# A change to a kernel

A Trainium2 kernel in Tile for eight cores. Each change is traced through the code before it is run; then its result is given, and at the end why.

## The inputs

From the reference program:

~~~python
kernel_name = 'mk_seq_postln_d1_jaxref_r4_8d1ddb'
~~~

The reference program's inputs, by name, type and shape, before any split over the cores:

~~~text
L0_attn_x: bfloat16 [4, 1024, 512]
L0_attn_Wq: bfloat16 [512, 1024]
L0_attn_Wk: bfloat16 [512, 256]
L0_attn_Wv: bfloat16 [512, 256]
L0_attn_Wo: bfloat16 [1024, 512]
L0_attn_lambda_q1: bfloat16 [32]
L0_attn_lambda_k1: bfloat16 [32]
L0_attn_lambda_q2: bfloat16 [32]
L0_attn_lambda_k2: bfloat16 [32]
L0_attn_gn_w: bfloat16 [1024]
L0_attn_gn_b: bfloat16 [1024]
L0_ffn_W_up: bfloat16 [2048, 512]
L0_ffn_W_gate: bfloat16 [2048, 512]
L0_ffn_W_down: bfloat16 [512, 2048]
~~~

## The kernel

This version passes the check below.

~~~python
import math
import ml_dtypes
import numpy as np
import concourse.bass as bass
import concourse.tile as tile
from concourse import mybir
BF = mybir.dt.bfloat16
F32 = mybir.dt.float32
I32 = mybir.dt.int32
ACT = mybir.ActivationFunctionType
ALU = mybir.AluOpType
AX = mybir.AxisListType
ENG = mybir.EngineType
GROUP = [list(range(8))]
T = 1024
SCALE = 1.0 / math.sqrt(32.0)
RL_LO = 1e-30
RL_HI = 1e20
def input_shard_spec():
    j = ("core_b", "hbm")
    r = ("core_a", "core_b", "hbm")
    return {
        "L0_attn_Wq": (None, j),
        "L0_attn_Wk": (None, j),
        "L0_attn_Wv": (None, j),
        "L0_attn_gn_w": (j,),
        "L0_attn_gn_b": (j,),
        "L0_ffn_W_up": (r, None),
        "L0_ffn_W_gate": (r, None),
        "L0_ffn_W_down": (None, r),
    }
def _tables():
    d = np.arange(128) % 32
    inv = 1.0 / 10000.0 ** ((d // 2) * 2 / 32.0)
    ang = inv[:, None] * np.arange(T)[None, :]
    cossin = np.concatenate([np.cos(ang), np.sin(ang)], axis=1)
    rot = np.zeros((128, 128), np.float32)
    for p in range(0, 128, 2):
        rot[p + 1, p] = -1.0
        rot[p, p + 1] = 1.0
    ident = np.eye(128, dtype=np.float32)
    blk = np.kron(np.eye(2), np.ones((64, 64))).astype(np.float32) / 64.0
    bf = ml_dtypes.bfloat16
    return cossin.astype(bf), np.concatenate([rot, ident], axis=1).astype(bf), blk
class Slots:
    def tile(self, *a, **k):
        return self.pool.tile(*a, **k)
class Two:
    def __init__(self, pool):
        self.pool, self.order, self.held = pool, ["m0", "m1"], set()
        self.used, self.step = {}, 0
    def free(self):
        for t in self.order:
            if t not in self.held:
                return t, self.used.get(t) == self.step
        return None, True
    def tile(self, shape, dtype, tag=None, name=None, hold=False):
        t, _ = self.free()
        self.order.remove(t)
        self.order.append(t)
        self.used[t] = self.step
        if hold:
            self.held.add(t)
        tile = self.pool.tile(shape, dtype, tag=t, name=name)
        self.last = t
        return tile
    def close(self, t):
        self.held.discard(t)
        self.used[t] = self.step
def kernel(tc, ins, outs):
    nc = tc.nc
    x = ins["L0_attn_x"]
    out = outs[0]
    cossin_np, rotid_np, blk_np = _tables()
    cs_d = nc.inline_tensor(cossin_np, name="cs_tab")
    ri_d = nc.inline_tensor(rotid_np, name="ri_tab")
    bo_d = nc.inline_tensor(blk_np, name="bo_tab")
    with (
        tc.tile_pool(name="const", bufs=1) as cp,
        tc.tile_pool(name="big", bufs=5) as bp,
        tc.tile_pool(name="work", bufs=2) as wp,
        tc.tile_pool(name="psM", bufs=1, space=bass.MemoryType.PSUM) as psM_,
        tc.manual_schedule(engines={ENG.PE, ENG.Activation, ENG.Pool, ENG.DVE}),
    ):
        pid = nc.sync.partition_id()
        psS = Slots()
        psM = Two(psM_)
        xt = [bp.tile([128, 8, 512], BF, tag="big", name=f"x{b}") for b in range(2)]
        xsrc = [x[bass.ds((pid // 4) * 2 + b, 1), :, :].rearrange("o (n p) d -> p (o n) d", p=128) for b in range(2)]
        cs_src = cs_d[:, :].rearrange("p (c t) -> p c t", c=2)
        rotid = cp.tile([128, 256], BF, name="rotid")
        rot = rotid[:, 0:128]
        ident = rotid[:, 128:256]
        wk1 = cp.tile([128, 4, 64], BF, name="wk1")
        wq = cp.tile([128, 4, 256], BF, name="wq")
        wv = cp.tile([128, 4, 64], BF, name="wv")
        cs = cp.tile([128, 2, T], BF, name="cs")
        wnat = bp.tile([128, 4, 1024], BF, tag="big", name="wnat")
        wu_n = wnat[:, 0, :].rearrange("p (n d) -> p n d", n=2)
        wg_n = wnat[:, 1, :].rearrange("p (n d) -> p n d", n=2)
        wd_n = wnat[:, 2, :].rearrange("p (n d) -> p n d", n=4)
        lam4 = cp.tile([128, 4, 32], BF, name="lam4")
        gnwb = cp.tile([128, 2, 2], BF, name="gnwb")
        bones = cp.tile([128, 128], F32, name="bones")
        wo = cp.tile([128, 8, 512], BF, name="wo")
        xres = cp.tile([128, 4, 512], BF, name="xres")
        nc.scalar.dma_start(out=rotid[:], in_=ri_d[:, :])
        nc.scalar.dma_start(out=wk1[:], in_=ins["L0_attn_Wk"][:, :].rearrange("(k p) f -> p k f", p=128))
        nc.scalar.dma_start(out=wq[:], in_=ins["L0_attn_Wq"][:, :].rearrange("(k p) f -> p k f", p=128))
        def load_x(b, n0):
            for n in range(n0, n0 + 4, 2):
                nc.sync.dma_start(out=xt[b][:, n : n + 2, :], in_=xsrc[b][:, n : n + 2, :])
        load_x(0, 0)
        nc.sync.dma_start(out=cs[:, :, 0:512], in_=cs_src[:, :, 0:512])
        nc.sync.dma_start(out=wv[:], in_=ins["L0_attn_Wv"][:, :].rearrange("(k p) f -> p k f", p=128))
        load_x(0, 4)
        nc.sync.dma_start(out=cs[:, :, 512:T], in_=cs_src[:, :, 512:T])
        for n, k in enumerate(("q1", "k1", "q2", "k2")):
            nc.sync.dma_start(out=lam4[:, n, :], in_=ins["L0_attn_lambda_" + k][None, :].to_broadcast([128, 32]))
        nc.sync.dma_start(out=wu_n, in_=ins["L0_ffn_W_up"][:, :].rearrange("(n p) d -> p n d", p=128))
        nc.sync.dma_start(out=wg_n, in_=ins["L0_ffn_W_gate"][:, :].rearrange("(n p) d -> p n d", p=128))
        nc.sync.dma_start(out=wd_n, in_=ins["L0_ffn_W_down"][:, :].rearrange("(n p) e -> p n e", p=128))
        load_x(1, 0)
        load_x(1, 4)
        nc.sync.dma_start(out=gnwb[:, 0, :], in_=ins["L0_attn_gn_w"][:].rearrange("(b p) -> p b", p=128))
        nc.sync.dma_start(out=gnwb[:, 1, :], in_=ins["L0_attn_gn_b"][:].rearrange("(b p) -> p b", p=128))
        nc.sync.dma_start(out=bones[:], in_=bo_d[:, :])
        nc.sync.dma_start(out=wo[:], in_=ins["L0_attn_Wo"][:, :].rearrange("(k p) d -> p k d", p=128))
        nc.sync.dma_start(out=xres[:], in_=x[:, bass.ds(pid * 128, 128), :].rearrange("b p d -> p b d"))
        warm = cp.tile([128, 512], BF, name="warm")
        nc.vector.memset(warm[:], 0.0)
        vaug = [cp.tile([128, 8, 65], BF, name=f"va{b}") for b in range(2)]
        neghalf = cp.tile([128, 2], F32, name="neghalf")
        nc.gpsimd.memset(neghalf[:], -0.5)
        for b in range(2):
            nc.gpsimd.memset(vaug[b][:, :, 64:65], 1.0)
        onesf = cp.tile([128, 128], F32, name="onesf")
        nc.gpsimd.memset(onesf[:], 1.0 / (2048 * 512))
        tri = cp.tile([128, 128], BF, name="tri")
        nc.gpsimd.memset(tri[:], 1.0)
        nc.gpsimd.affine_select(out=tri[:], in_=tri[:], pattern=[[1, 128]], compare_op=ALU.is_ge, fill=0.0, base=0, channel_multiplier=-1)
        one1 = cp.tile([128, 1], F32, name="one1")
        nc.gpsimd.memset(one1[:], 1.0)
        wk = cp.tile([128, 4, 2, 64], BF, name="wk")
        for c in range(2):
            nc.vector.tensor_copy(out=wk[:, :, c, :], in_=wk1[:])
        qk = [cp.tile([128, 3, T], BF, name=f"qr{b}") for b in range(2)]
        class Project:
            def __init__(self, b):
                self.b = b
                self.xT = bp.tile([128, 4, T], BF, tag="big", name=f"xT{b}")
                self.state = {}
            def xpose(self, n, act=False):
                b = self.b
                pt = psM.tile([128, 2, 4, 128], BF, tag="m", name=f"pt{b}_{n}")
                for a in range(2):
                    for k in range(4):
                        nc.tensor.transpose(pt[:, a, k, :], xt[b][:, n + a, k * 128 : (k + 1) * 128], ident)
                dst = self.xT[:, :, n * 128 : (n + 2) * 128].rearrange("p k (a c) -> p a k c", a=2)
                if act:
                    nc.scalar.copy(out=dst, in_=pt[:])
                else:
                    nc.vector.tensor_copy(out=dst, in_=pt[:])
            def proj(self, h, blk, dense=False):
                b = self.b
                if dense:
                    pp = psS.tile([128, 2, 512], F32, tag="S", name=f"pp{b}{h}{blk}")
                    dst, rdst = pp[:, 0, :], pp[:, 1, :]
                else:
                    pp = psM.tile([128, 512], F32, tag="m", name=f"pp{b}{h}{blk}")
                    dst, rdst = pp[:], None
                for k in range(4):
                    w = wk[:, k, :, :] if blk == 2 else wq[:, k, blk * 128 : (blk + 1) * 128]
                    nc.tensor.matmul(dst, lhsT=w, rhs=self.xT[:, k, h * 512 : (h + 1) * 512], start=(k == 0), stop=(k == 3))
                def evac():
                    qs = wp.tile([128, 512], BF, tag="qs", bufs=3, name=f"qs{b}{h}{blk}")
                    nc.scalar.copy(out=qs[:], in_=dst)
                    t1 = wp.tile([128, 512], BF, tag="t1", name=f"t1{b}{h}{blk}")
                    eng = nc.vector if dense else nc.gpsimd
                    eng.tensor_tensor(out=t1[:], in0=qs[:], in1=cs[:, 0, h * 512 : h * 512 + 512], op=ALU.mult)
                    self.state[h, blk] = (qs, t1, rdst)
                if dense:
                    evac()
                else:
                    return evac
            def rope(self, h, blk):
                b, qr = self.b, qk[self.b]
                qs, t1, pr = self.state.pop((h, blk))
                if pr is None:
                    prt = psM.tile([128, 512], F32, tag="m", name=f"pr{b}{h}{blk}")
                    pr = prt[:]
                nc.tensor.matmul(pr, lhsT=rot, rhs=qs[:], start=True, stop=True)
                t2 = wp.tile([128, 512], BF, tag="t2", name=f"t2{b}{h}{blk}")
                nc.vector.tensor_tensor(out=t2[:], in0=pr, in1=cs[:, 1, h * 512 : h * 512 + 512], op=ALU.mult)
                nc.vector.tensor_tensor(out=qr[:, blk, h * 512 : (h + 1) * 512], in0=t1[:], in1=t2[:], op=ALU.add)
            def vproj(self, h):
                b = self.b
                pv = psM.tile([128, 4, 64], F32, tag="m", name=f"pv{b}{h}")
                for n in range(4):
                    for k in range(4):
                        nc.tensor.matmul(pv[:, n, :], lhsT=self.xT[:, k, (4 * h + n) * 128 : (4 * h + n + 1) * 128], rhs=wv[:, k, :], start=(n == 0 and k == 0), stop=(k == 3), skip_group_check=True)
                nc.vector.tensor_copy(out=vaug[b][:, 4 * h : 4 * h + 4, 0:64], in_=pv[:])
            def half_dense(self, h):
                self.xpose(4 * h)
                self.xpose(4 * h + 2, act=True)
                self.proj(h, 2, True)
                self.proj(h, 0, True)
                self.rope(h, 2)
                self.proj(h, 1, True)
                self.rope(h, 0)
                self.vproj(h)
                self.rope(h, 1)
            def dense(self):
                self.xpose(0)
                self.xpose(2, act=True)
                self.proj(0, 2, True)
                self.proj(0, 0, True)
                self.rope(0, 2)
                self.xpose(4)
                self.proj(0, 1, True)
                self.rope(0, 0)
                self.xpose(6, act=True)
                self.vproj(0)
                self.rope(0, 1)
                self.proj(1, 2, True)
                self.proj(1, 0, True)
                self.rope(1, 2)
                if self.b == 0:
                    ternary_abs(0)
                self.proj(1, 1, True)
                self.rope(1, 0)
                if self.b == 0:
                    ternary_abs(1)
                self.vproj(1)
                self.rope(1, 1)
                if self.b == 0:
                    ternary_abs(2)
            def half_units(self, h):
                u = [lambda n=n: self.xpose(4 * h + 2 * n) for n in range(2)]
                u.append(lambda: self.proj(h, 2))
                u.append(lambda: self.vproj(h))
                u.append(lambda: self.rope(h, 2))
                u.append(lambda: self.proj(h, 0))
                u.append(lambda: self.rope(h, 0))
                u.append(lambda: self.proj(h, 1))
                u.append(lambda: self.rope(h, 1))
                return u
        W = {}
        W["part"] = cp.tile([128, 3], F32, name="wpart")
        def ternary_abs(n):
            nc.scalar.activation(out=wnat[:, 3, :], in_=wnat[:, n, :], func=ACT.Abs, accum_out=W["part"][:, n : n + 1])
        def ternary_gather():
            allp = cp.tile([128, 8, 3], F32, name="allp")
            with tc.collective(replica_groups=GROUP, shared_outs=[allp[:]], sems=1) as cc:
                (s0,) = cc.sems
                inc = cc.remote_dma_broadcast_einops(allp[:], W["part"][:], remote_sem=s0, repeat="R p f -> S p R f")
                cc.wait_inc(s0, inc, acquire=[allp[:]])
            W["allp"] = allp
        def ternary_scale():
            tot = cp.tile([128, 3], F32, name="wtot")
            nc.vector.tensor_reduce(out=tot[:], in_=W["allp"][:].rearrange("p r f -> p f r"), axis=AX.X, op=ALU.add)
            pw = psM.tile([128, 512], F32, tag="m", name="pw")
            nc.tensor.matmul(pw[:, 0:3], lhsT=onesf[:], rhs=tot[:], start=True, stop=True)
            sc = cp.tile([128, 3], F32, name="wsc")
            nc.vector.tensor_scalar(out=sc[:], in0=pw[:, 0:3], scalar1=1e-8, scalar2=None, op0=ALU.add)
            th = cp.tile([128, 2, 3], F32, name="wth")
            nc.vector.tensor_scalar(out=th[:, 0, :], in0=sc[:], scalar1=0.5, scalar2=None, op0=ALU.mult)
            nc.vector.tensor_scalar(out=th[:, 1, :], in0=sc[:], scalar1=-0.5, scalar2=None, op0=ALU.mult)
            ssum = cp.tile([128, 1], F32, name="ssum")
            nc.vector.tensor_tensor(out=ssum[:], in0=sc[:, 1:2], in1=sc[:, 2:3], op=ALU.mult)
            nc.vector.tensor_tensor(out=ssum[:], in0=ssum[:], in1=th[:, 0, 0:1], op=ALU.mult)
            W["th"], W["ssum"] = th, ssum
            W["wsend"] = bp.tile([128, 3072], BF, tag="big", name="wsend")
        def ternary_quant(n, half):
            sl = slice(half * 512, half * 512 + 512)
            w, c, th = wnat[:, n, sl], wnat[:, 3, sl], W["th"]
            nc.vector.tensor_scalar(out=c, in0=w, scalar1=th[:, 0, n : n + 1], scalar2=None, op0=ALU.is_gt)
            nc.vector.tensor_scalar(out=w, in0=w, scalar1=th[:, 1, n : n + 1], scalar2=-1.0, op0=ALU.is_ge, op1=ALU.add)
            nc.gpsimd.tensor_tensor(out=w, in0=w, in1=c, op=ALU.add)
        def ternary_pose(n):
            tq = wnat[:, n, :]
            na, nb = (2, 4) if n < 2 else (4, 2)
            ws = W["wsend"][:, n * 1024 : (n + 1) * 1024].rearrange("p (k a c) -> p a k c", k=nb, a=na)
            pt = psM.tile([128, na, nb, 128], BF, tag="m", name=f"wtp{n}")
            for i in range(na):
                for k in range(nb):
                    s = (i * nb + k) * 128
                    nc.tensor.transpose(pt[:, i, k, :], tq[:, s : s + 128], ident)
            nc.vector.tensor_copy(out=ws, in_=pt[:])
        def ternary_send():
            wall = cp.tile([128, 8, 3072], BF, name="wall")
            with tc.collective(replica_groups=GROUP, shared_outs=[wall[:]], sems=1) as cc:
                (s0,) = cc.sems
                inc = cc.remote_dma_broadcast_einops(wall[:], W["wsend"][:], remote_sem=s0, repeat="R p f -> S p R f")
                cc.wait_inc(s0, inc, acquire=[wall[:]])
            W["wall"] = wall
        OTs = [bp.tile([128, 2, T], BF, tag="OT", bufs=2, name=f"OT{b}") for b in range(2)]
        bst = [cp.tile([128, 2, 4, 6], F32, name=f"bst{b}") for b in range(2)]
        rls = [cp.tile([128, 16, 4], F32, name=f"rl{b}") for b in range(2)]
        Os = {}
        late = []
        seen = [set(), set()]
        quads = []
        for b in range(2):
            for i in range(7, 3, -1):
                for blk in range(2):
                    for ii in (i, 7 - i):
                        quads += [(b, ii, blk, j) for j in range(ii + 1)]
        quartets = [quads[n : n + 4] for n in range(0, len(quads), 4)]
        NS = len(quads) // 3
        HALF = NS // 2
        LAG = 2
        Stile, etile, accs = {}, {}, {}
        def scores(u):
            S = psS.tile([128, 3, 4, 128], F32, tag="S", name=f"S{u}")
            for q in range(4):
                for s in range(3):
                    k, rg = divmod(3 * u + s, 4)
                    b, i, blk, j = quartets[k][q]
                    qr = qk[b]
                    ps = slice(rg * 32, rg * 32 + 32)
                    nc.tensor.matmul(
                        S[:, s, q, :],
                        lhsT=qr[ps, 2, j * 128 : (j + 1) * 128],
                        rhs=qr[ps, blk, i * 128 : (i + 1) * 128],
                        start=True, stop=True, skip_group_check=True,
                    )
            Stile[u] = S
        post = []
        def flush():
            while post:
                post.pop(0)()
        def exps(u):
            e = wp.tile([128, 3, 4, 128], BF, tag="e", bufs=6, name=f"e{u}")
            nc.scalar.activation(out=e[:].rearrange("p s q t -> p (s q t)"), in_=Stile.pop(u)[:].rearrange("p s q t -> p (s q t)"), func=ACT.Exp, scale=SCALE)
            flush()
            etile[u] = e
        def mask(u):
            for k in range(3 * u // 4, (3 * u + 2) // 4 + 1):
                s0, s1 = max(4 * k - 3 * u, 0), min(4 * k + 4 - 3 * u, 3)
                for q, (b, i, blk, j) in enumerate(quartets[k]):
                    if j == i:
                        dg = etile[u][:, s0:s1, q, :]
                        nc.vector.tensor_tensor(out=dg, in0=dg, in1=tri[:, None, :].to_broadcast([128, s1 - s0, 128]), op=ALU.mult)
        def av(n, step):
            k, q = divmod(n, 4)
            b, i, blk, j = quartets[k][q]
            if j == 0:
                t, busy = psM.free()
                if t is None or (busy and ready(n) >= step - LAG):
                    return False
                accs[b, i, blk] = psM.tile([128, 4, 65], F32, hold=True, name=f"acc{b}{i}{blk}"), psM.last
            acc, t = accs[b, i, blk]
            for m in range(4):
                u, s = divmod(4 * k + m, 3)
                nc.tensor.matmul(
                    acc[:, m, :], lhsT=etile[u][:, s, q, :], rhs=vaug[b][:, j, :],
                    start=(j == 0 and m == 0), stop=(j == i), skip_group_check=True,
                )
            if j == i:
                psM.close(t)
                finish_block(b, i, blk, acc)
                if blk == 1:
                    late.append((step + 2, b, lambda: transpose_O(b, i)))
            return True
        def ready(n):
            return (4 * (n // 4) + 3) // 3
        def finish_block(b, i, blk, acc):
            if blk == 0:
                Os[b, i] = wp.tile([128, 2, 128], BF, tag="O", bufs=4, name=f"O{b}{i}")
            O = Os[b, i]
            rl = rls[b][:, 2 * i + blk, :]
            ac = wp.tile([128, 4, 65], F32, tag="ac", bufs=4, name=f"ac{b}{i}{blk}")
            nc.vector.tensor_copy(out=ac[:], in_=acc[:])
            nc.vector.reciprocal(out=rl, in_=ac[:, :, 64])
            cf = wp.tile([128, 4], F32, tag="cf", bufs=4, name=f"cf{b}{i}{blk}")
            nc.vector.tensor_tensor(out=cf[:], in0=rl, in1=lamrow[:], op=ALU.mult)
            nrm = wp.tile([128, 2, 2, 64], F32, tag="nrm", bufs=3, name=f"nrm{b}{i}{blk}")
            nc.gpsimd.tensor_tensor(out=nrm[:].rearrange("p a m f -> p (a m) f"), in0=ac[:, :, 0:64], in1=cf[:, :, None].to_broadcast([128, 4, 64]), op=ALU.mult)
            nc.gpsimd.tensor_tensor(out=O[:, blk, :].rearrange("p (a f) -> p a f", a=2), in0=nrm[:, :, 0, :], in1=nrm[:, :, 1, :], op=ALU.add)
        def transpose_O(b, i):
            O, OT = Os.pop((b, i)), OTs[b]
            po = psM.tile([128, 2, 128], BF, tag="m", name=f"po{b}{i}")
            for blk in range(2):
                nc.tensor.transpose(po[:, blk, :], O[:, blk, :], ident)
            nc.vector.tensor_copy(out=OT[:, :, i * 128 : (i + 1) * 128], in_=po[:])
            seen[b].add(i)
            q = i // 2
            if 2 * q in seen[b] and 2 * q + 1 in seen[b]:
                for blk in range(2):
                    nc.vector.bn_stats(out=bst[b][:, blk, q, :], in_=OT[:, blk, q * 256 : (q + 1) * 256])
        def guard_check(b):
            ext = cp.tile([128, 2], F32, name=f"ext{b}")
            flat = rls[b][:].rearrange("p a m -> p (a m)")
            nc.vector.tensor_reduce(out=ext[:, 0:1], in_=flat, axis=AX.X, op=ALU.min)
            nc.vector.tensor_reduce(out=ext[:, 1:2], in_=flat, axis=AX.X, op=ALU.max)
            tot = cp.tile([128, 1], F32, name=f"rsum{b}")
            nc.vector.tensor_reduce(out=tot[:], in_=flat, axis=AX.X, op=ALU.add)
            bad = cp.tile([128, 1], F32, name=f"bad{b}")
            nc.vector.tensor_scalar(out=bad[:], in0=ext[:, 0:1], scalar1=RL_LO, scalar2=None, op0=ALU.is_ge)
            nc.vector.scalar_tensor_tensor(out=bad[:], in0=ext[:, 1:2], scalar=RL_HI, in1=bad[:], op0=ALU.is_le, op1=ALU.mult)
            nc.vector.scalar_tensor_tensor(out=bad[:], in0=tot[:], scalar=64 * RL_HI, in1=bad[:], op0=ALU.is_le, op1=ALU.mult)
            nc.vector.tensor_scalar(out=bad[:], in0=bad[:], scalar1=-1.0, scalar2=1.0, op0=ALU.mult, op1=ALU.add)
            W["bad", b] = bad
        def guard_flag(b):
            bad = W["bad", b]
            pb = psM.tile([1, 1], F32, tag="m", name=f"pb{b}")
            nc.tensor.matmul(pb[:], lhsT=bad[:], rhs=one1[:], start=True, stop=True)
            flag = cp.tile([1, 1], I32, name=f"flag{b}")
            nc.vector.tensor_copy(out=flag[:], in_=pb[:])
            W["flag", b] = flag
        def guard(b):
            flag = W["flag", b]
            rv = nc.values_load(flag[0:1, 0:1], skip_runtime_bounds_check_because="only compared with zero")
            with tc.If(rv > 0):
                exact_attention(b)
        def exact_attention(b):
            qr, va, OT = qk[b], vaug[b], OTs[b]
            qflat = qr[:].rearrange("p c t -> p (c t)")
            OTflat = OT[:].rearrange("p c t -> p (c t)")
            sx = bp.tile([128, T], F32, tag="big", name=f"xs{b}")
            xe = bp.tile([128, 2, T], BF, tag="big", name=f"xe{b}")
            msk = bp.tile([128, 2 * T], F32, tag="big", name=f"xk{b}")
            mx = wp.tile([128, 1], F32, tag="xm", bufs=1, name=f"xm{b}")
            rl = wp.tile([128, 4], F32, tag="xrl", bufs=1, name=f"xrl{b}")
            nrm = wp.tile([128, 2, 2, 64], F32, tag="xn", bufs=1, name=f"xn{b}")
            O = wp.tile([128, 128], BF, tag="xO", bufs=1, name=f"xO{b}")
            qsel = wp.tile([128, 128], BF, tag="xq", bufs=1, name=f"xq{b}")
            nc.gpsimd.memset(msk[:], 0.0)
            nc.gpsimd.affine_select(out=msk[:], in_=msk[:], pattern=[[-1, 2 * T]], compare_op=ALU.is_ge, fill=-3.0e38, base=T, channel_multiplier=1)
            with tc.For_i(0, 2) as blk:
                with tc.For_i(0, 8) as i:
                    acc = psM.tile([128, 4, 65], F32, hold=True, name=f"xacc{b}")
                    tacc = psM.last
                    nc.vector.tensor_copy(out=qsel[:], in_=qflat[:, bass.ds(blk * T + i * 128, 128)])
                    for rg in range(4):
                        ps = slice(rg * 32, rg * 32 + 32)
                        for h in range(2):
                            Sx = psM.tile([128, 512], F32, tag="m", name=f"xS{b}{rg}{h}")
                            nc.tensor.matmul(Sx[:], lhsT=qsel[ps, :], rhs=qr[ps, 2, h * 512 : (h + 1) * 512], start=True, stop=True)
                            nc.vector.tensor_tensor(out=sx[:, h * 512 : (h + 1) * 512], in0=Sx[:], in1=msk[:, bass.ds(T - i * 128 + h * 512, 512)], op=ALU.add)
                        nc.vector.tensor_reduce(out=mx[:], in_=sx[:], axis=AX.X, op=ALU.max)
                        nc.vector.tensor_scalar(out=sx[:], in0=sx[:], scalar1=mx[:, 0:1], scalar2=None, op0=ALU.subtract)
                        nc.scalar.activation(out=xe[:, 0, :], in_=sx[:], func=ACT.Exp, scale=SCALE)
                        pt = psM.tile([128, 8, 128], BF, tag="m", name=f"xp{b}{rg}")
                        for j in range(8):
                            nc.tensor.transpose(pt[:, j, :], xe[:, 0, j * 128 : (j + 1) * 128], ident)
                        nc.vector.tensor_copy(out=xe[:, 1, :], in_=pt[:].rearrange("p a b -> p (a b)"))
                        for j in range(8):
                            nc.tensor.matmul(acc[:, rg, :], lhsT=xe[:, 1, j * 128 : (j + 1) * 128], rhs=va[:, j, :], start=(rg == 0 and j == 0), stop=(j == 7), skip_group_check=True)
                    nc.vector.reciprocal(out=rl[:], in_=acc[:, :, 64])
                    nc.vector.tensor_tensor(out=nrm[:].rearrange("p a m f -> p (a m) f"), in0=acc[:, :, 0:64], in1=rl[:, :, None].to_broadcast([128, 4, 64]), op=ALU.mult)
                    nc.vector.scalar_tensor_tensor(
                        out=O[:].rearrange("p (a f) -> p a f", a=2),
                        in0=nrm[:, :, 1, :], scalar=nlam[:, 0:1], in1=nrm[:, :, 0, :], op0=ALU.mult, op1=ALU.add,
                    )
                    psM.close(tacc)
                    po = psM.tile([128, 128], BF, tag="m", name=f"xpo{b}")
                    nc.tensor.transpose(po[:], O[:], ident)
                    nc.vector.tensor_copy(out=OTflat[:, bass.ds(blk * T + i * 128, 128)], in_=po[:])
            for q in range(4):
                for blk in range(2):
                    nc.vector.bn_stats(out=bst[b][:, blk, q, :], in_=OT[:, blk, q * 256 : (q + 1) * 256])
        def group_norm_a(b):
            mv = cp.tile([128, 2, 2], F32, name=f"mv{b}")
            for blk in range(2):
                nc.vector.bn_aggr(out=mv[:, blk, :], in_=bst[b][:, blk, :, :].rearrange("p a b -> p (a b)"))
            sq = cp.tile([128, 2, 1], F32, name=f"sq{b}")
            nc.vector.tensor_tensor(out=sq[:], in0=mv[:, :, 0:1], in1=mv[:, :, 0:1], op=ALU.mult)
            nc.vector.tensor_tensor(out=mv[:, :, 1:2], in0=mv[:, :, 1:2], in1=sq[:], op=ALU.add)
            W["mv", b] = mv
        def group_norm_b(b):
            mv, OT = W["mv", b], OTs[b]
            pg = psM.tile([128, 512], F32, tag="m", name=f"pg{b}")
            nc.tensor.matmul(pg[:, 0:4], lhsT=bones[:], rhs=mv[:].rearrange("p a b -> p (a b)"), start=True, stop=True)
            gs = cp.tile([128, 2, 2], F32, name=f"gs{b}")
            nc.vector.tensor_copy(out=gs[:].rearrange("p a b -> p (a b)"), in_=pg[:, 0:4])
            gv = cp.tile([128, 2], F32, name=f"gv{b}")
            nc.vector.tensor_tensor(out=gv[:], in0=gs[:, :, 0], in1=gs[:, :, 0], op=ALU.mult)
            nc.vector.tensor_tensor(out=gv[:], in0=gs[:, :, 1], in1=gv[:], op=ALU.subtract)
            nc.vector.tensor_scalar(out=gv[:], in0=gv[:], scalar1=1e-5, scalar2=None, op0=ALU.add)
            nc.gpsimd.tensor_tensor(out=gv[:], in0=gv[:], in1=neghalf[:], op=ALU.pow)
            ga = cp.tile([128, 2], F32, name=f"ga{b}")
            nc.vector.tensor_tensor(out=ga[:], in0=gv[:], in1=gn08[:, 0, :], op=ALU.mult)
            gc = cp.tile([128, 2], F32, name=f"gc{b}")
            nc.vector.tensor_tensor(out=gc[:], in0=gs[:, :, 0], in1=ga[:], op=ALU.mult)
            nc.vector.tensor_tensor(out=gc[:], in0=gn08[:, 1, :], in1=gc[:], op=ALU.subtract)
            snd = bp.tile([128, 8, 256], BF, tag="snd", bufs=1, name=f"snd{b}")
            for blk in range(2):
                nc.vector.tensor_scalar(
                    out=snd[:, :, blk * 128 : (blk + 1) * 128],
                    in0=OT[:, blk, :].rearrange("p (r t) -> p r t", r=8),
                    scalar1=ga[:, blk : blk + 1], scalar2=gc[:, blk : blk + 1], op0=ALU.mult, op1=ALU.add,
                )
            W["snd", b] = snd
        def norm_send(b):
            snd = W["snd", b]
            rcv = cp.tile([128, 8, 256], BF, name=f"rcv{b}")
            col = tc.collective(replica_groups=GROUP, shared_outs=[rcv[:]], sems=1)
            cc = col.__enter__()
            (s0,) = cc.sems
            inc = cc.remote_dma_broadcast_einops(rcv[:], snd[:], remote_sem=s0, rearrange="R p S f -> S p R f")
            rcvs[b] = rcv
            def arrive():
                cc.wait_inc(s0, inc, acquire=[rcv[:]])
                col.__exit__(None, None, None)
            return arrive
        rcvs = {}
        def layernorm(u, o, nm):
            st = wp.tile([128, 6], F32, tag="lnst", name=f"lnst{nm}")
            nc.vector.bn_stats(out=st[:], in_=u)
            mv = wp.tile([128, 2], F32, tag="lnmv", name=f"lnmv{nm}")
            nc.vector.bn_aggr(out=mv[:], in_=st[:])
            rs = wp.tile([128, 1], F32, tag="lnrs", name=f"lnrs{nm}")
            nc.vector.tensor_scalar(out=rs[:], in0=mv[:, 1:2], scalar1=1e-5, scalar2=None, op0=ALU.add)
            nc.gpsimd.tensor_tensor(out=rs[:], in0=rs[:], in1=neghalf[:, 0:1], op=ALU.pow)
            return lambda: nc.vector.tensor_scalar(out=o, in0=u, scalar1=mv[:, 0:1], scalar2=rs[:, 0:1], op0=ALU.subtract, op1=ALU.mult)
        class Ffn:
            open, ln = False, None
            def __init__(self, b):
                self.b = b
                self.x1 = cp.tile([128, 2, 512], BF, name=f"x1{b}")
                self.x1T = cp.tile([128, 4, 256], BF, name=f"x1T{b}")
                self.hid = None
                self.y2 = cp.tile([128, 2, 512], BF, name=f"y2{b}")
                self.oall = {}
            def wo(self, g, k0, n):
                b, rcv = self.b, rcvs[self.b]
                if k0 == 0:
                    self.py, self.tpy = psM.tile([128, 512], F32, hold=True, name=f"py{b}{g}"), psM.last
                py, self.open = self.py, k0 + n < 8
                for k in range(k0, k0 + n):
                    s, blk = g * 4 + k // 2, k % 2
                    nc.tensor.matmul(py[:], lhsT=rcv[:, s, blk * 128 : (blk + 1) * 128], rhs=wo[:, k, :], start=(k == 0), stop=(k == 7))
                if not self.open:
                    psM.close(self.tpy)
                    u = wp.tile([128, 512], F32, tag="u", name=f"u{b}{g}")
                    nc.vector.tensor_tensor(out=u[:], in0=py[:], in1=xres[:, 2 * g + b, :], op=ALU.add)
                    self.ln = layernorm(u[:], self.x1[:, g, :], f"a{b}{g}")
            def norm(self):
                ln, self.ln = self.ln, None
                ln()
            def pose(self, g):
                b = self.b
                pt = psM.tile([128, 4, 128], BF, tag="m", name=f"px{b}{g}")
                for k in range(4):
                    nc.tensor.transpose(pt[:, k, :], self.x1[:, g, k * 128 : (k + 1) * 128], ident)
                nc.vector.tensor_copy(out=self.x1T[:, :, g * 128 : (g + 1) * 128], in_=pt[:])
            def expert(self, r):
                b, wall, th_ = self.b, W["wall"], W["th"]
                if self.hid is None:
                    self.hid = bp.tile([128, 16, 256], BF, tag="big", name=f"hid{b}")
                pu = psS.tile([128, 2, 512], F32, tag="S", name=f"pu{b}{r}")
                for w in range(2):
                    for q in range(2):
                        for k in range(4):
                            o = w * 1024 + k * 256 + q * 128
                            nc.tensor.matmul(
                                pu[:, w, q * 256 : (q + 1) * 256], lhsT=wall[:, r, o : o + 128], rhs=self.x1T[:, k, :],
                                start=(k == 0 and q == 0), stop=(k == 3), skip_group_check=True,
                            )
                th = wp.tile([128, 512], F32, tag="th", name=f"th{b}{r}")
                nc.scalar.activation(out=th[:], in_=pu[:, 0, :], func=ACT.Tanh, scale=th_[:, 0, 0:1])
                ug = wp.tile([128, 512], F32, tag="ug", name=f"ug{b}{r}")
                nc.vector.scalar_tensor_tensor(out=ug[:], in0=th[:], scalar=1.0, in1=pu[:, 0, :], op0=ALU.add, op1=ALU.mult)
                nc.vector.tensor_tensor(out=self.hid[:, 2 * r : 2 * r + 2, :].rearrange("p a t -> p (a t)"), in0=ug[:], in1=pu[:, 1, :], op=ALU.mult)
            def down(self, g):
                b, wall = self.b, W["wall"]
                self.pd = psM.tile([128, 512], F32, tag="m", name=f"pd{b}{g}")
                for k in range(16):
                    nc.tensor.matmul(self.pd[:], lhsT=self.hid[:, k, g * 128 : (g + 1) * 128], rhs=wall[:, k // 2, 2048 + (k % 2) * 512 : 2048 + (k % 2) * 512 + 512], start=(k == 0), stop=(k == 15))
                z = wp.tile([128, 512], F32, tag="u", name=f"z{b}{g}")
                nc.vector.scalar_tensor_tensor(out=z[:], in0=self.pd[:], scalar=W["ssum"][:, 0:1], in1=self.x1[:, g, :], op0=ALU.mult, op1=ALU.add)
                layernorm(z[:], self.y2[:, g, :], f"b{b}{g}")()
            def gather_out(self, g):
                oall = bp.tile([128, 8, 512], BF, tag="big", name=f"oall{self.b}{g}")
                col = tc.collective(replica_groups=GROUP, shared_outs=[oall[:]], sems=1)
                cc = col.__enter__()
                (s0,) = cc.sems
                inc = cc.remote_dma_broadcast_einops(oall[:], self.y2[:, g, :], remote_sem=s0, repeat="R p f -> S p R f")
                def store():
                    cc.wait_inc(s0, inc, acquire=[oall[:]])
                    col.__exit__(None, None, None)
                    nc.sync.dma_start(out=out[2 * g + self.b, :, :].rearrange("(r p) d -> p r d", p=128), in_=oall[:])
                return store
        with tc.tile_pool(name="psA", bufs=3, space=bass.MemoryType.PSUM) as psS.pool:
            pwarm = psS.tile([128, 2, 512], F32, tag="S", name="pwarm")
            for n in range(10):
                nc.tensor.matmul(pwarm[:, n % 2, :], lhsT=warm[:, 0:128], rhs=warm[:], start=True, stop=True)
            P0, P1 = Project(0), Project(1)
            P0.dense()
            P1.dense()
        lprod = cp.tile([128, 2, 32], F32, name="lprod")
        lsum = cp.tile([128, 2], F32, name="lsum")
        lexp = cp.tile([128, 2], F32, name="lexp")
        nlam = cp.tile([128, 1], F32, name="nlam")
        lamrow = cp.tile([128, 4], F32, name="lamrow")
        gn08 = cp.tile([128, 2, 2], F32, name="gn08")
        def lambdas():
            nc.vector.tensor_tensor(out=lprod[:], in0=lam4[:, 0:4:2, :], in1=lam4[:, 1:4:2, :], op=ALU.mult)
            nc.vector.tensor_reduce(out=lsum[:], in_=lprod[:], axis=AX.X, op=ALU.add)
            nc.scalar.activation(out=lexp[:], in_=lsum[:], func=ACT.Exp)
            nc.vector.tensor_tensor(out=nlam[:], in0=lexp[:, 1:2], in1=lexp[:, 0:1], op=ALU.subtract)
            nc.vector.tensor_scalar(out=nlam[:], in0=nlam[:], scalar1=-0.2, scalar2=None, op0=ALU.add)
            nc.vector.memset(lamrow[:], 1.0)
            nc.vector.tensor_copy(out=lamrow[:, 1:4:2], in_=nlam[:].to_broadcast([128, 2]))
        ffn0, ffn1 = Ffn(0), Ffn(1)
        fill = []
        tern = [(7, ternary_scale)] + [(12 + 3 * n, lambda n=n: ternary_pose(n)) for n in range(3)]
        arrive = [None, None]
        NQ = len(quads)
        GATE = NQ // 2 + 8
        def pop(u):
            bank, busy = psM.free()
            if ffn0.ln and not ffn0.open:
                ffn0.norm()
            if fill and ffn0.open:
                fill.pop(0)()
            elif not bank:
                return
            elif late and late[0][0] <= u - (3 if busy else 0):
                late.pop(0)[2]()
            elif busy:
                return
            elif tern and tern[0][0] <= u:
                tern.pop(0)[1]()
            elif fill:
                fill.pop(0)()
        with tc.tile_pool(name="psB", bufs=2, space=bass.MemoryType.PSUM) as psS.pool:
            scores(0)
            n = u = 0
            stage, t0 = 0, 0
            while n < NQ:
                psM.step = u
                if u < NS:
                    exps(u)
                if u + 1 < NS:
                    scores(u + 1)
                if u == 0:
                    lambdas()
                    ternary_gather()
                pop(u)
                m = 0
                while n < NQ and m < 5 and ready(n) <= u - LAG and not (n == GATE and stage < 2) and av(n, u):
                    n += 1
                    m += 1
                if 9 <= u < 15:
                    ternary_quant((u - 9) // 2, (u - 9) % 2)
                if u >= 20 and not tern and "wall" not in W:
                    ternary_send()
                if u == 21:
                    nc.vector.tensor_scalar(out=gn08[:], in0=gnwb[:], scalar1=0.8, scalar2=None, op0=ALU.mult)
                if stage == 0 and n > NQ // 2:
                    guard_check(0)
                    stage = 1
                elif stage == 1 and n == GATE and not (late and late[0][1] == 0):
                    guard_flag(0)
                    guard(0)
                    group_norm_a(0)
                    stage, t0 = 2, u
                elif stage == 2 and psM.free()[0]:
                    group_norm_b(0)
                    stage = 3
                elif stage == 3:
                    arrive[0] = norm_send(0)
                    stage, t0 = 4, u
                elif stage == 4 and u == t0 + 5:
                    arrive[0]()
                    for g in range(2):
                        fill += [lambda g=g, k0=k0: ffn0.wo(g, k0, 3 if k0 < 6 else 2) for k0 in (0, 3, 6)]
                    fill += [lambda: ffn0.pose(0), lambda: ffn0.pose(1)]
                if u < NS:
                    mask(u)
                u += 1
            print("LEFT", len(fill), u, t0)
            while fill or ffn0.ln:
                if ffn0.ln and not ffn0.open:
                    ffn0.norm()
                if fill:
                    fill.pop(0)()
        with tc.tile_pool(name="psC", bufs=3, space=bass.MemoryType.PSUM) as psS.pool:
            experts = [lambda r=r: ffn0.expert(r) for r in range(8)]
            def more():
                if experts:
                    experts.pop(0)()
            more()
            while late:
                late.pop(0)[2]()
            guard_check(1)
            more()
            more()
            guard_flag(1)
            more()
            guard(1)
            group_norm_a(1)
            more()
            group_norm_b(1)
            more()
            arrive[1] = norm_send(1)
            while experts:
                more()
            ffn0.down(0)
            arrive[1]()
            for g in range(2):
                ffn1.wo(g, 0, 8)
                ffn1.norm()
            ffn0.down(1)
            ffn1.pose(0)
            ffn1.pose(1)
            ffn0.gather_out(0)()
            ffn0.gather_out(1)()
            for r in range(8):
                ffn1.expert(r)
            for g in range(2):
                ffn1.down(g)
                ffn1.gather_out(g)()
~~~

## The check

Each version is built for the chip and then run in the instruction-level simulator with its race detector on. The run must end, and the outputs must be finite and agree with the reference within bounds. A version can fail by a data race, a semaphore race, a deadlock, NaN or inf, wrong values, a read of memory that it has not written, or a refusal by the build. The simulator fills memory that was never written with NaN and refuses most reads of bytes that still belong to an earlier tile. Tile gives a tile its slot at its first write; tiles of one tag take their slots in the order in which the code first writes them, while other ready work may be reordered; a deadlock over slots is found when the kernel is built.

## Change 1, to the kernel above

~~~diff
--- before.py
+++ after.py
@@ -176,7 +176,7 @@
                     qs = wp.tile([128, 512], BF, tag="qs", bufs=3, name=f"qs{b}{h}{blk}")
                     nc.scalar.copy(out=qs[:], in_=dst)
                     t1 = wp.tile([128, 512], BF, tag="t1", name=f"t1{b}{h}{blk}")
-                    eng = nc.vector if dense else nc.gpsimd
+                    eng = nc.vector if blk == 2 else nc.gpsimd
                     eng.tensor_tensor(out=t1[:], in0=qs[:], in1=cs[:, 0, h * 512 : h * 512 + 512], op=ALU.mult)
                     self.state[h, blk] = (qs, t1, rdst)
                 if dense:
@@ -211,8 +211,9 @@
                 self.vproj(h)
                 self.rope(h, 1)
             def dense(self):
-                self.xpose(0)
-                self.xpose(2, act=True)
+                if self.b == 0:
+                    self.xpose(0)
+                    self.xpose(2, act=True)
                 self.proj(0, 2, True)
                 self.proj(0, 0, True)
                 self.rope(0, 2)
@@ -226,10 +227,12 @@
                 self.proj(1, 0, True)
                 self.rope(1, 2)
                 if self.b == 0:
+                    P1.xpose(0)
                     ternary_abs(0)
                 self.proj(1, 1, True)
                 self.rope(1, 0)
                 if self.b == 0:
+                    P1.xpose(2, act=True)
                     ternary_abs(1)
                 self.vproj(1)
                 self.rope(1, 1)
@@ -298,7 +301,7 @@
         bst = [cp.tile([128, 2, 4, 6], F32, name=f"bst{b}") for b in range(2)]
         rls = [cp.tile([128, 16, 4], F32, name=f"rl{b}") for b in range(2)]
         Os = {}
-        late = []
+        late, lazy = [], []
         seen = [set(), set()]
         quads = []
         for b in range(2):
@@ -331,7 +334,7 @@
             while post:
                 post.pop(0)()
         def exps(u):
-            e = wp.tile([128, 3, 4, 128], BF, tag="e", bufs=6, name=f"e{u}")
+            e = wp.tile([128, 3, 4, 128], BF, tag="e", bufs=5, name=f"e{u}")
             nc.scalar.activation(out=e[:].rearrange("p s q t -> p (s q t)"), in_=Stile.pop(u)[:].rearrange("p s q t -> p (s q t)"), func=ACT.Exp, scale=SCALE)
             flush()
             etile[u] = e
@@ -388,9 +391,11 @@
             q = i // 2
             if 2 * q in seen[b] and 2 * q + 1 in seen[b]:
                 for blk in range(2):
-                    nc.vector.bn_stats(out=bst[b][:, blk, q, :], in_=OT[:, blk, q * 256 : (q + 1) * 256])
+                    lazy.append(lambda blk=blk: nc.vector.bn_stats(out=bst[b][:, blk, q, :], in_=OT[:, blk, q * 256 : (q + 1) * 256]))
         def guard_check(b):
             ext = cp.tile([128, 2], F32, name=f"ext{b}")
+            while lazy and b == 1:
+                lazy.pop(0)()
             flat = rls[b][:].rearrange("p a m -> p (a m)")
             nc.vector.tensor_reduce(out=ext[:, 0:1], in_=flat, axis=AX.X, op=ALU.min)
             nc.vector.tensor_reduce(out=ext[:, 1:2], in_=flat, axis=AX.X, op=ALU.max)
@@ -507,11 +512,11 @@
             return arrive
         rcvs = {}
         def layernorm(u, o, nm):
-            st = wp.tile([128, 6], F32, tag="lnst", name=f"lnst{nm}")
+            st = wp.tile([128, 6], F32, tag="lnst", bufs=3, name=f"lnst{nm}")
             nc.vector.bn_stats(out=st[:], in_=u)
-            mv = wp.tile([128, 2], F32, tag="lnmv", name=f"lnmv{nm}")
+            mv = wp.tile([128, 2], F32, tag="lnmv", bufs=3, name=f"lnmv{nm}")
             nc.vector.bn_aggr(out=mv[:], in_=st[:])
-            rs = wp.tile([128, 1], F32, tag="lnrs", name=f"lnrs{nm}")
+            rs = wp.tile([128, 1], F32, tag="lnrs", bufs=3, name=f"lnrs{nm}")
             nc.vector.tensor_scalar(out=rs[:], in0=mv[:, 1:2], scalar1=1e-5, scalar2=None, op0=ALU.add)
             nc.gpsimd.tensor_tensor(out=rs[:], in0=rs[:], in1=neghalf[:, 0:1], op=ALU.pow)
             return lambda: nc.vector.tensor_scalar(out=o, in0=u, scalar1=mv[:, 0:1], scalar2=rs[:, 0:1], op0=ALU.subtract, op1=ALU.mult)
@@ -534,7 +539,7 @@
                     nc.tensor.matmul(py[:], lhsT=rcv[:, s, blk * 128 : (blk + 1) * 128], rhs=wo[:, k, :], start=(k == 0), stop=(k == 7))
                 if not self.open:
                     psM.close(self.tpy)
-                    u = wp.tile([128, 512], F32, tag="u", name=f"u{b}{g}")
+                    u = wp.tile([128, 512], F32, tag="u", bufs=3, name=f"u{b}{g}")
                     nc.vector.tensor_tensor(out=u[:], in0=py[:], in1=xres[:, 2 * g + b, :], op=ALU.add)
                     self.ln = layernorm(u[:], self.x1[:, g, :], f"a{b}{g}")
             def norm(self):
@@ -559,19 +564,23 @@
                                 pu[:, w, q * 256 : (q + 1) * 256], lhsT=wall[:, r, o : o + 128], rhs=self.x1T[:, k, :],
                                 start=(k == 0 and q == 0), stop=(k == 3), skip_group_check=True,
                             )
-                th = wp.tile([128, 512], F32, tag="th", name=f"th{b}{r}")
-                nc.scalar.activation(out=th[:], in_=pu[:, 0, :], func=ACT.Tanh, scale=th_[:, 0, 0:1])
-                ug = wp.tile([128, 512], F32, tag="ug", name=f"ug{b}{r}")
-                nc.vector.scalar_tensor_tensor(out=ug[:], in0=th[:], scalar=1.0, in1=pu[:, 0, :], op0=ALU.add, op1=ALU.mult)
-                nc.vector.tensor_tensor(out=self.hid[:, 2 * r : 2 * r + 2, :].rearrange("p a t -> p (a t)"), in0=ug[:], in1=pu[:, 1, :], op=ALU.mult)
+                def evac():
+                    th = wp.tile([128, 512], F32, tag="th", name=f"th{b}{r}")
+                    nc.scalar.activation(out=th[:], in_=pu[:, 0, :], func=ACT.Tanh, scale=th_[:, 0, 0:1])
+                    ug = wp.tile([128, 512], F32, tag="ug", name=f"ug{b}{r}")
+                    nc.vector.scalar_tensor_tensor(out=ug[:], in0=th[:], scalar=1.0, in1=pu[:, 0, :], op0=ALU.add, op1=ALU.mult)
+                    nc.vector.tensor_tensor(out=self.hid[:, 2 * r : 2 * r + 2, :].rearrange("p a t -> p (a t)"), in0=ug[:], in1=pu[:, 1, :], op=ALU.mult)
+                return evac
             def down(self, g):
                 b, wall = self.b, W["wall"]
                 self.pd = psM.tile([128, 512], F32, tag="m", name=f"pd{b}{g}")
                 for k in range(16):
                     nc.tensor.matmul(self.pd[:], lhsT=self.hid[:, k, g * 128 : (g + 1) * 128], rhs=wall[:, k // 2, 2048 + (k % 2) * 512 : 2048 + (k % 2) * 512 + 512], start=(k == 0), stop=(k == 15))
-                z = wp.tile([128, 512], F32, tag="u", name=f"z{b}{g}")
+            def rest(self, g):
+                b = self.b
+                z = wp.tile([128, 512], F32, tag="u", bufs=3, name=f"z{b}{g}")
                 nc.vector.scalar_tensor_tensor(out=z[:], in0=self.pd[:], scalar=W["ssum"][:, 0:1], in1=self.x1[:, g, :], op0=ALU.mult, op1=ALU.add)
-                layernorm(z[:], self.y2[:, g, :], f"b{b}{g}")()
+                return layernorm(z[:], self.y2[:, g, :], f"b{b}{g}")
             def gather_out(self, g):
                 oall = bp.tile([128, 8, 512], BF, tag="big", name=f"oall{self.b}{g}")
                 col = tc.collective(replica_groups=GROUP, shared_outs=[oall[:]], sems=1)
@@ -640,7 +649,7 @@
                     lambdas()
                     ternary_gather()
                 pop(u)
-                m = 0
+                m, n0 = 0, n
                 while n < NQ and m < 5 and ready(n) <= u - LAG and not (n == GATE and stage < 2) and av(n, u):
                     n += 1
                     m += 1
@@ -654,6 +663,8 @@
                     guard_check(0)
                     stage = 1
                 elif stage == 1 and n == GATE and not (late and late[0][1] == 0):
+                    while lazy:
+                        lazy.pop(0)()
                     guard_flag(0)
                     guard(0)
                     group_norm_a(0)
@@ -669,10 +680,11 @@
                     for g in range(2):
                         fill += [lambda g=g, k0=k0: ffn0.wo(g, k0, 3 if k0 < 6 else 2) for k0 in (0, 3, 6)]
                     fill += [lambda: ffn0.pose(0), lambda: ffn0.pose(1)]
-                if u < NS:
-                    mask(u)
+                if 1 <= u <= NS:
+                    mask(u - 1)
+                if lazy and (len(lazy) > 4 or n == n0 or psM.step not in psM.used.values()):
+                    lazy.pop(0)()
                 u += 1
-            print("LEFT", len(fill), u, t0)
             while fill or ffn0.ln:
                 if ffn0.ln and not ffn0.open:
                     ffn0.norm()
@@ -680,15 +692,17 @@
                     fill.pop(0)()
         with tc.tile_pool(name="psC", bufs=3, space=bass.MemoryType.PSUM) as psS.pool:
             experts = [lambda r=r: ffn0.expert(r) for r in range(8)]
+            evacs = []
             def more():
                 if experts:
-                    experts.pop(0)()
+                    evacs.append(experts.pop(0)())
+                while evacs:
+                    evacs.pop(0)()
             more()
             while late:
                 late.pop(0)[2]()
             guard_check(1)
-            more()
-            more()
+            evacs += [experts.pop(0)() for _ in range(2)]
             guard_flag(1)
             more()
             guard(1)
@@ -700,17 +714,23 @@
             while experts:
                 more()
             ffn0.down(0)
+            z0 = ffn0.rest(0)
             arrive[1]()
-            for g in range(2):
-                ffn1.wo(g, 0, 8)
-                ffn1.norm()
+            ffn1.wo(0, 0, 8)
+            z0()
+            n0, ffn1.ln = ffn1.ln, None
+            ffn1.wo(1, 0, 8)
+            n0()
             ffn0.down(1)
+            ffn1.norm()
             ffn1.pose(0)
             ffn1.pose(1)
+            ffn0.rest(1)()
             ffn0.gather_out(0)()
             ffn0.gather_out(1)()
             for r in range(8):
-                ffn1.expert(r)
+                ffn1.expert(r)()
             for g in range(2):
                 ffn1.down(g)
+                ffn1.rest(g)()
                 ffn1.gather_out(g)()
~~~

### Trace

1. The hunks, in order.
 - `evac`: the `t1` multiply for blk 0 and 1 moves to Pool; blk 2 stays on the vector engine (tags `qs`, `t1`).
 - `dense`: the first two transposes of P1 move into P0 (tags `big` and m0/m1).
 - `lazy`: `bn_stats` are queued rather than issued.
 - `e`: bufs 6 to 5.
 - `guard_check`: drains `lazy` for b=1.
 - `lnst`, `lnmv`, `lnrs`, `u`: 3 bufs each.
 - `expert`: returns `evac`.
 - `down`: split into `down` (matmuls into `self.pd`) and `rest` (z and layernorm).
 - Loop: `mask(u - 1)`, lazy pops, a flush before `guard_flag(0)`; a print goes.
 - Tail: `evacs`, and a new order of `down`, `rest`, `wo`, `norm`, `pose`.

2. Pool `t1`. `eng.tensor_tensor(out=t1[:], in0=qs[:], in1=cs[...])` has only SBUF operands, so Pool's lack of a PSUM port does not matter. `t1` has two slots. proj(0,2) and proj(0,0) take them, and rope(0,2) is written before proj(0,1) needs the third. Each later proj also follows a rope that frees a slot. No cycle.

3. Early P1 transposes. `P0, P1 = Project(0), Project(1)` runs before `P0.dense()`, so the name exists. `big` has five slots, and x0, wnat, x1, xT0, xT1 are exactly five. `xt[1]` is loaded by `load_x(1, 0)`, which covers columns n=0..3 read by `xpose(0)` and `xpose(2)`. P1 still issues xpose(4) and xpose(6) itself. Every column of xT1 is written before its proj.

4. Does the later mask miss an `av`? `av` at step u takes quads with `ready(n) <= u - LAG`, so its newest tile is u-2. Tile u-2 was masked at step u-1. The last tile, 47, is masked at u=48=NS and read at u=49 or later. This closes.

5. Do five `e` slots suffice? There are 144 quads, NS=48, three per step. `exps(u)` needs tile u-5 fully read, and `scores(u+2)` needs `exps(u)` through the two S slots. So by the end of step u, n must be at least 4*floor((3u-9)/4), while readiness allows 4*floor((3u-3)/4). A busy bank defers a block start by one step only, since `ready(n) >= step - LAG` then fails, and five per step exceeds any one-step growth of 4. At the gate, n=80 is reached at u=28 or 29. The last b=0 transposes leave `late` by u=28, so stage 2 comes by u=29. At u=30 quads 80..83 are ready (tile 27), and the need is n=84 by u=31. That closes.

6. `lazy`. Each lambda binds blk, and b, q, OT belong to its own call. All b=0 entries are flushed before `guard_flag(0)` and `group_norm_a(0)`, and b=1 entries in `guard_check(1)`, after `late` is drained. `bst` is fully written before `bn_aggr`.

7. Space. `e` loses one slot of 3072 bytes; `u` gains 2048, and the three statistics tags gain a few bytes each. The total shrinks.

8. `evacs`. Expert 0 is evacuated at once. Experts 1 and 2 hold two S slots; expert 3 takes the third, which expert 0's evacuation frees or which is unused. The `more()` before `guard(1)` then runs evacuations 1 to 3. No write waits on something later.

9. Tail, first part. `ffn0.down(0)` then `z0 = ffn0.rest(0)`: pd is read immediately. `ffn1.wo(0, 0, 8)` and `wo(1, 0, 8)` each hold a bank and close it. The `u` order is z00, u10, u11, z01; z0() is written before `wo(1)`, so z01's slot is freed ahead of it. `n0` saves the first norm before `self.ln` is overwritten. Nothing is lost.

10. Tail, second part. The written order is `ffn0.down(1)`, `ffn1.norm()`, `ffn1.pose(0)`, `ffn1.pose(1)`, `ffn0.rest(1)()`. Which banks do these take? `Two.tile` ignores the passed tag: it takes the first unheld name of `order` and appends it at the end. At this point `held` is empty: each acc was closed at j == i, each `py` by `psM.close(self.tpy)`, each exact-path acc by `psM.close(tacc)`. So the names alternate strictly: pd takes A, `px10` takes B, `px11` takes A again. The pool is `psM` with `bufs=1`, so A has one slot.

11. Is pd free when `px11` is first written? Its last reader is in `rest`: `scalar_tensor_tensor(out=z[:], in0=self.pd[:], ...)`, now written after `pose(1)`. A slot is released only after all accessors of its tile. So the PE transposes of `pose(1)` wait for z. z is on the vector engine, behind `nc.vector.tensor_copy(out=self.x1T[...], in_=pt[:])` of `pose(1)`, which waits for those same transposes.

12. Could the vector engine run z first? `tc.manual_schedule(engines={ENG.PE, ENG.Activation, ENG.Pool, ENG.DVE})` names both PE and DVE, which reads as keeping their written order. The Trainium skill describes the vector engine's queue as strict FIFO, so nothing passes the copy at run time either. The cycle is: transposes of `px11` wait for the release of pd, the release waits for z, z waits behind the copy, the copy waits for the transposes. In the earlier form z stood inside `down`, before both poses. `py` is protected by `hold=True`; pd has no hold.

13. Remaining places. For ffn1, `down(g)` is followed at once by `rest(g)()`, and `ffn1.expert(r)()` evacuates each tile; both are in order.

14. Weighing. Steps 2 to 9 show no fault. The slot cycle of steps 10 to 12 does not depend on timing, given written order on DVE. The forecast is a deadlock over the PSUM slot of `pd`, found at build. The remaining doubt is whether manual scheduling lets z move ahead of the copy.

Verdict before the run: it deadlocks (chance of passing: 6 in 100).

### Result

The version deadlocked.

~~~text
concourse.bass_interp.DeadlockException: Deadlock detected!
Tile px11_3082 (needed by I-3083, InstMatmult from kernel.py::552) is waiting for a slot of tag 'm1' of pool 'psM' (bufs=1); all of that tag's slots are held by pd01_3058.
If the tiles on a line above must be live at the same time, raise bufs= for their tag or give some of them another tag.
Core 0, ins I-3084, InstMatmult from kernel.py::552 deadlocked waiting for instruction I-3083, InstMatmult from kernel.py::552 to start in instruction I-3084
Core 0, ins I-3085, InstMatmult from kernel.py::552 deadlocked waiting for instruction I-3084, InstMatmult from kernel.py::552 to start in instruction I-3085
Core 0, ins I-3087, InstTensorCopy from kernel.py::553 deadlocked waiting for instruction I-3083, InstMatmult from kernel.py::552 to complete in instruction I-3087
Core 0, ins I-3087, InstTensorCopy from kernel.py::553 deadlocked waiting for instruction I-3085, InstMatmult from kernel.py::552 to complete in instruction I-3087
Core 0, ins I-3087, InstTensorCopy from kernel.py::553 deadlocked waiting for instruction I-3086, InstMatmult 
~~~

## Trying a fix

Steps 10 to 12 found this fault: px11 waits for the one m1 slot, held by pd01, whose reader in `ffn0.rest(1)()` is written after `pose(1)`. The repair issues that reader before `pose(1)`; the final normalisation can stay after it.

~~~diff
--- before.py
+++ after.py
@@ -725,6 +725,7 @@
             ffn1.norm()
             ffn1.pose(0)
+            z1 = ffn0.rest(1)
             ffn1.pose(1)
-            ffn0.rest(1)()
+            z1()
             ffn0.gather_out(0)()
             ffn0.gather_out(1)()
~~~

The z operation now reads pd01 ahead of the copy of px11, so m1 is released without waiting for `pose(1)`. The second z takes the slot of z00, already read by `z0()`, and three statistics slots suffice. No tile is added. The remaining risk is a fault after px11 that the build did not reach; `hid1` and the `oall` tiles keep their former order in `big`, so it appears small. Chance of passing: 91 in 100.

The patched version passed the check.

The run confirms that the build now gets past `px11` and that outputs agree; the patched version was not run on a chip. The patch cures the fault for the check. It gives up a little of the change: z and its statistics stand ahead of the copy of `pose(1)`, while the final normalisation stays behind it. Another repair is to let `ffn1.pose` take its tiles from the S tag, which has three slots in `psC`.

## Why change 1 failed

The rule is that a tile's slot passes on only after every accessor of the tile, so a reader must not stand, in a kept engine order, behind work that needs that slot. The single slot comes from `bufs=1` in `psM`, and the kept order from `tc.manual_schedule` with ENG.DVE listed. Before the change z stood inside `down`, so both poses came after the read that emptied pd.

On a chip. The build stops while the instructions are being ordered, so no program exists and nothing reaches a chip.

The trace in hindsight. The forecast was right, by the right cause. Steps 10 to 12 decided it: strict alternation, one slot per name, and z behind the copy. The message settles the doubt about z moving ahead, on which step 12 rested only on a reading of `manual_schedule`.

Step 9 holds: `u` has three slots and z01 is the third `u` tile after z00, so z01 takes the slot of z00, which z0(), written before `wo(1)`, reads last. The patched version keeps that order and passes.

To carry over. When the read that empties a PSUM tile is moved later under a manual schedule, count the tiles first written in between on the same rotating single-slot tags, and check whether the moved read now stands behind work that needs its slot.
